# A change to a kernel

A Trainium2 kernel in raw Bass. Each change is traced through the code before it is run; then its result is given, and at the end why.

## The inputs

The reference program's inputs, by name, type and shape:

~~~text
x: float32 [2, 512, 256]
ctx_1024: float32 [2, 1024, 256]
mask_1x1xSxS2_ik0: int32 [1, 1, 512, 1024]
mask_BxSxS2_bk0: bool [2, 512, 1024]
L0_xattn_Wq: float32 [256, 256]
L0_xattn_bq: float32 [256]
L0_xattn_Wk: float32 [256, 256]
L0_xattn_bk: float32 [256]
L0_xattn_Wv: float32 [256, 256]
L0_xattn_bv: float32 [256]
L0_xattn_Wo: float32 [256, 256]
L0_xattn_bo: float32 [256]
L0_ffn_w_red: float32 [256, 16]
L0_ffn_wg: float32 [8, 16]
L0_ffn_W1: float32 [8, 256, 512]
L0_ffn_b1: float32 [8, 512]
L0_ffn_W2: float32 [8, 512, 256]
L0_ffn_b2: float32 [8, 256]
L1_xattn_Wq: float32 [256, 256]
L1_xattn_Wk: float32 [256, 256]
L1_xattn_Wv: float32 [256, 256]
L1_xattn_gq: float32 [256]
L1_xattn_bq: float32 [256]
L1_xattn_gk: float32 [256]
L1_xattn_bk: float32 [256]
L1_xattn_gv: float32 [256]
L1_xattn_bv: float32 [256]
L1_ffn_sg: float32 [704, 256]
L1_ffn_su: float32 [704, 256]
L1_ffn_sd: float32 [256, 704]
L1_ffn_rg: float32 [7, 704, 256]
L1_ffn_ru: float32 [7, 704, 256]
L1_ffn_rd: float32 [7, 256, 704]
L1_ffn_wr: float32 [7, 256]
L1_ffn_rb: float32 [7]
~~~

## The kernel

This version passes the check below. Parts that the changes do not touch are left out, as marked.

~~~python
from contextlib import ExitStack
import concourse.bass as bass
from concourse import mybir
F32 = mybir.dt.float32
BF16 = mybir.dt.bfloat16
I32 = mybir.dt.int32
U32 = mybir.dt.uint32
U8 = mybir.dt.uint8
ALU = mybir.AluOpType
ACT = mybir.ActivationFunctionType
AX = mybir.AxisListType.X
D = 256
H = 16
HD = 16
NB = 2
S = 512
SK = 1024
FK = 256
NT = NB * S // 128
# ... lines 20 to 27 left out
EPS = 1e-5
BIG = -3.0e38
SLOT = 2 * 2 * F1 + NJ1 * D
ROW1 = D + 4
# ... lines 32 to 39 stand in the diff
    def __init__(self, sem, n=0):
        self.sem, self.n = sem, n
    def up(self):
        self.n += 1
        return self.sem, 1
    def now(self):
        return self.sem, self.n
def build(nc, A, out):
    ctx = ExitStack()
    pe, dve, act, pool, sp = nc.tensor, nc.vector, nc.scalar, nc.gpsimd, nc.sync
    made = {}
    def sem(name):
        if name not in made:
            made[name] = ctx.enter_context(nc.semaphore(name))
        return made[name]
    def sb(name, shape, dt):
        return ctx.enter_context(nc.sbuf_tensor(name, shape, dt))
    X = sb("X", [128, NT, D], F32)
    XT = sb("XT", [128, 2, NT * 128], F32)
    CT = sb("CT", [128, 2 * SK], F32)
    CTf = CT[:, 0:1024].rearrange("p (k n) -> p k n", k=2)
    CTg = CT[:, :].rearrange("p (k n) -> p k n", k=2)
    WP = sb("WP", [128, 4, 2, D], F32)
# ... lines 63 to 69 stand in the diff
    XL = VR[:, 2 * F1:2 * F1 + 2 * ROW1].rearrange("p (a n) -> p a n", a=2)
    PR = sb("PR", [128, 4096], F32)
# ... lines 72 to 79 left out
    XN = PR[:, 0:2048].rearrange("p (t c) -> p t c", c=D)
# ... lines 81 to 83 left out
    W = sb("W", [128, 8 * SLOT], F32)
    a0 = 4 * SLOT
    QT = W[:, a0:a0 + 4096].rearrange("p (g n) -> p g n", g=NG)
    KT = W[:, a0 + 4096:a0 + 6144].rearrange("p (g n) -> p g n", g=NG)
    PX = [PR[:, :].rearrange("p (i n) -> p i n", i=8), W[:, a0 + 6144:a0 + 10240].rearrange("p (i n) -> p i n", i=8)]
# ... lines 89 to 95 stand in the diff
    OS = W[:, a0 + 16384:a0 + 17408].rearrange("p (i n) -> p i n", i=2)
    KTg = W[:, a0:a0 + 2048].rearrange("p (k n) -> p k n", k=2)
    QTg = W[:, a0 + 2048:a0 + 3072].rearrange("p (k n) -> p k n", k=2)
# ... lines 99 to 107 left out
    m1i = W[:, 13312:15360].bitcast(U8).rearrange("p (q n) -> p q n", q=8)
    masked1 = sb("masked1", [128, 2, FK], F32)
    mc = [W[:, 6144:6400].rearrange("p (q n) -> p q n", q=1), masked1[:, :, :]]
    mt = [W[:, 6400:6656], W[:, 6656:6912]]
    bsf = W[0:8, a0 + 14336:a0 + 14592]
# ... lines 113 to 115 left out
    b1r = W[0:32, 15360:15488]
# ... lines 117 to 121 left out
    fsum = sb("fsum", [128, 12], F32)
    junk = sb("junk", [128, 1], F32)
    MV = sb("MV", [128, 32, 2], F32)
    ST = sb("ST", [128, 32, 6], F32)
    NW = sb("NW", [128, 5, 32], F32)
# ... lines 127 to 135 left out
    LG = sb("LG", [128, NT, 8], F32)
# ... lines 137 to 155 left out
    wrT = sb("wrT", [16, D], F32)
    ones16 = sb("ones16", [16, 128], F32)
    WGC = sb("WGC", [128, 2, 8], F32)
    wr = sb("wr", [128, 2, E1], F32)
    rbb = sb("rbb", [128, E1], F32)
    wgT = sb("wgT", [16, 8], F32)
# ... lines 162 to 164 left out
    PS = ctx.enter_context(nc.psum_tensor("PS", [128, 8, 512], F32))
# ... lines 166 to 169 left out
    x_v = A["x"].rearrange("(t p) c -> p t c", p=128)
# ... lines 171 to 173 left out
    def bb(ap, n):
        return ap.unsqueeze(len(ap.shape)).to_broadcast(list(ap.shape) + [n])
    def row_bc(ap):
        return ap.rearrange("(a n) -> a n", a=1).to_broadcast([128, ap.shape[0]])
# ... lines 178 to 184 stand in the diff
                   "g_mb": 9, "g_col": 32, "g_wp": 32, "g_ct": 32})
    def at(l, name, n):
        return sem(name), l * LAYER0[name] + n
    def ordered(names):
        return {n: i + 1 for i, n in enumerate(names)}
    NORMS = {True: ordered(["x0_0", "x0_1", "rows0_0", "rows0_1", "keys1", "vals1", "x1_0", "q1_0", "x1_1", "q1_1", "rows1_0",
# ... lines 191 to 194 left out
    COLUMN = {"x0_0": 0, "x0_1": 4, "rows0_0": 8, "rows0_1": 12, "keys1": 16, "vals1": 20, "x1_0": 24, "q1_0": 28, "x1_1": 0,
# ... lines 196 to 200 left out
        after = (["close1", "project1", "rows0_1", "x1_0", "q1_0"], ["rows1_1"])
# ... lines 202 to 255 left out
    def e_bank(use):
        return 3 + (E_USES[use] - 1) % 3
# ... lines 258 to 263 left out
            pe.wait_ge(sem("e_free"), E_USES[use] - 3)
# ... lines 265 to 272 left out
        return sem("e_free"), E_USES[use]
# ... lines 274 to 282 left out
    def freed(bank, ins):
        return ins.then_inc(sem(f"free{bank}"), 1)
    def filled(bank, ins):
        return ins.then_inc(sem(f"full{bank}"), 1)
    def turn4(bank, rows, k):
        for t in range(4):
            m = pe.transpose(PS[:, bank, t * 128:(t + 1) * 128], rows[t][:, k * 128:(k + 1) * 128], ident[:, :])
        return m
    def projected_T(bank, wi, fb, src):
        for k in range(2):
# ... lines 293 to 302 stand in the diff
        return m
    def heads(rows):
        return rows.rearrange("p (h v) -> p h v", v=32)[:, :, 0:HD]
# ... lines 306 to 309 left out
    def projected(bank, j, wi, src, c):
        for k in range(2):
            m = pe.matmul(half(bank, j), src[:, k, c:c + 128], WP[:, wi, k, :], start=(k == 0), stop=(k == 1))
        return m
    own = Steps(sem("dve_own"))
    pool_own = Steps(sem("pool_early"))
    def settle(v, ins):
        ins.then_inc(*v.up())
        dve.wait_ge(*v.now())
# ... lines 319 to 324 left out
        for _ in range(3):
# ... lines 326 to 346 left out
    def statistics(v, name, srcs, fast=True, come=None):
        last = yield from moments(v, COLUMN[name], srcs, come)
        last.then_inc(sem(NORM_SEM[fast]), 1)
        dve.wait_ge(sem(NORM_SEM[fast]), NORMS[fast][name])
    def settle_pool(p, ins):
        ins.then_inc(*p.up())
        pool.wait_ge(*p.now())
    def whole(steps):
        while True:
            try:
                next(steps)
            except StopIteration as end:
                return end.value
    def normal_dve(name, i, dst, src):
        c = COLUMN[name] + i
        return dve.tensor_scalar(dst, src, MV[:, c, 0:1], NW[:, 2, c:c + 1], ALU.subtract, ALU.mult)
    def normal_act(name, i, dst, src):
        c = COLUMN[name] + i
        return act.activation(dst, src, ACT.Identity, bias=NW[:, 4, c:c + 1], scale=NW[:, 2, c:c + 1])
# ... lines 366 to 369 left out
    def load_rows(l):
        for i, n in enumerate(["bv", "bo"] if l == 0 else ["gv", "bv"]):
            sp.dma_start(BC[:, i, :], row_bc(A[f"L{l}_xattn_{n}"])).then_inc(sem("bc"), 16)
# ... lines 373 to 401 left out
        return m
# ... lines 403 to 412 stand in the diff
        settle(v, dve.tensor_reduce(left, c, AX, ALU.add))
        yield
        settle(v, dve.tensor_tensor(u, u, c, ALU.mult))
        settle(v, dve.tensor_reduce(fsum[:, 3:4], u, AX, ALU.add))
        yield
        settle(v, dve.tensor_tensor(some, some, fsum[:, 3:4], ALU.add))
        settle(v, dve.tensor_scalar(some, some, 0.0, None, ALU.is_equal))
        yield
        settle(v, dve.tensor_scalar(left, left, 0.0, None, ALU.is_gt))
        settle(v, dve.tensor_tensor(some, some, left, ALU.mult))
        if n:
            settle(v, dve.tensor_tensor(both, both, some, ALU.mult))
        else:
# ... lines 426 to 445 stand in the diff
        pool.memset(onesb[:, :], 1.0).then_inc(c, 1)
# ... lines 447 to 452 left out
        for dst, pattern in ((iota_e, [[1, 16]]), (iota_j, [[128, 8]]), (iota_t, [[1, TILES1]])):
# ... lines 454 to 456 left out
        pool.memset(NM[:, :, :, :], 0.0).then_inc(c, 1)
# ... lines 458 to 463 stand in the diff
            pool.wait_ge(sem("bias_parts"), 2 * s + 1)
            pool.tensor_tensor(bsf, bsf, bsp[:, s, :], ALU.subtract).then_inc(sem("bias_parts"), 1)
            pool.wait_ge(sem("bias_parts"), 2 * s + 2)
            pool.tensor_copy(bsp[:, s + 1, :], bsf).then_inc(sem("bias_parts"), 1)
# ... lines 468 to 470 left out
        pool.wait_ge(c, CONSTS)
# ... lines 472 to 474 left out
        pool.iota(RB[1][:, 0, R_TOKEN:R_TOKEN + 1].bitcast(I32), pattern=[[0, 1]], base=NB * S, channel_multiplier=1
                  ).then_inc(sem("pads"), 1)
# ... lines 477 to 598 stand in the diff
        dve.wait_ge(sem("vals_ps"), j // 2 + 1)
        dve.tensor_tensor(by_value(VV[:, j, :]), by_head(half(4 + j // 2, j)), by_head(BC[:, 0, :]), ALU.add
                          ).then_inc(sem("vals"), 1)
    def by_value(row):
        return row[:, 0:H * VW].rearrange("p (h v) -> p h v", v=VW)[:, :, 0:HD]
    def dve_wg():
        dve.wait_ge(*m_full("wg"))
# ... lines 606 to 611 stand in the diff
        pool.tensor_tensor(wgq[:, :], wgT[:, :], wgT[:, :], ALU.mult).then_inc(sem("wg_sq"), 1)
# ... lines 613 to 616 left out
        for _ in range(4):
# ... lines 618 to 624 left out
        pool.wait_ge(*at(0, "bc", 32))
        for t in range(NT):
            pool.tensor_tensor(X[:, t, :], X[:, t, :], BC[:, 1, :], ALU.add).then_inc(sem("x_bo"), 1)
    def pe_scores(l, s, i):
        if s == STEPS:
            return
# ... lines 631 to 638 stand in the diff
        for q in range(2):
            c = 512 * b + 128 * (2 * (i // 4) + q)
            m = pe.matmul(PS[:, bank, q * FK:(q + 1) * FK], QT[r:r + 32, g, c:c + 128],
# ... lines 642 to 644 left out
        b, g, i, use = s // 4, s % 4, HEADS_W[k], ("weights", l, s, k)
# ... lines 646 to 648 left out
        bank = e_claim(use)
# ... lines 650 to 707 left out
    def pe_beside(l, n, gap):
# ... lines 709 to 737 left out
        else:
# ... lines 739 to 749 left out
                    turned_heads(e_claim(f"q1t1_{g}"), RB[1], g).then_inc(sem("e_full"), 1)
# ... lines 751 to 767 stand in the diff
        if gap % 2 or len(tops) > 2:
# ... lines 769 to 798 left out
        use = ("top", l, s, i)
# ... lines 800 to 805 left out
        qt = QT[:, s % 4, 512 * (s // 4):512 * (s // 4) + 512]
# ... lines 807 to 812 left out
        dst = OB[:, b, :, 64 * g:64 * (g + 1)].rearrange("p q (j d) -> p q j d", d=HD)
# ... lines 814 to 856 left out
                                 ).then_inc(sem("stats"), 1)
        dve.wait_ge(sem("stats"), NORMS[True][name])
# ... lines 859 to 885 left out
                dve.wait_ge(sem("stats"), NORMS[True]["x1_1"])
# ... lines 887 to 891 left out
                dve.wait_ge(sem("stats"), NORMS[True]["q1_1"])
# ... lines 893 to 897 left out
    def dve_step(l, n, v, late, pieces=None):
        for gap in range(4):
# ... lines 900 to 909 left out
                dve_add_max(l, n + 1)
# ... lines 911 to 918 stand in the diff
        ps = PS[:, m_bank(use), :]
        if hf == 0:
            dve.tensor_reduce(fsum[:, 8 + b:9 + b], ps, AX, ALU.add).then_inc(sem("m_free"), 1)
        else:
            dve.tensor_reduce(fsum[:, 10 + b:11 + b], ps[:, 0:FK], AX, ALU.add).then_inc(sem("counts_own"), 1)
            dve.tensor_copy(masked1[:, b, :], ps[:, FK:2 * FK]).then_inc(sem("m_free"), 1)
    def counts_rest(v, b):
        dve.wait_ge(sem("counts_own"), b + 1)
        dve.wait_ge(*m_freed(f"count{b}_1"))
        settle(v, dve.tensor_tensor(fsum[:, 1 + b:2 + b], fsum[:, 8 + b:9 + b], fsum[:, 10 + b:11 + b], ALU.add))
        yield
        yield from key_counts_rest(v, 1 + b, masked1[:, b, :], mt[1])
    def full_free(bank, use):
        return sem(f"free{bank}"), USES[bank][use]
    def act_weights(l, s, k):
        use = ("weights", l, s, k)
        act.wait_ge(*e_full(use))
        if s >= 2 and k == 0:
            act.wait_ge(*full(6, ("outputs", l, s - 2)))
        act.activation(PX[s % 2][:, HEADS_W[k], :], PS[:, e_bank(use), :], ACT.Exp).then_inc(sem("e_free"), 1)
    def act_take_out(l, s):
# ... lines 940 to 942 left out
        for bank in banks:
# ... lines 944 to 956 left out
        act.wait_ge(sem("stats"), NORMS[fast][name])
# ... lines 958 to 961 left out
        act.wait_ge(sem("stats"), NORMS[fast][name])
# ... lines 963 to 975 left out
    def act_beside(l, n, gap):
# ... lines 977 to 984 left out
        else:
            if (n, gap) == X1_ROWS:
                act.wait_ge(sem("stats"), NORMS[True]["x1_1"])
# ... lines 988 to 996 left out
                                   ).then_inc(sem("e_free"), 1)
            if (n, gap) == Q1_ROWS:
                act.wait_ge(sem("stats"), NORMS[True]["q1_1"])
# ... lines 1000 to 1002 left out
            for g in range(NG):
# ... lines 1004 to 1010 stand in the diff
# ... lines 1011 to 1019 left out
    def pe_general(l):
# ... lines 1021 to 1036 left out
        for b in range(NB):
            pe.wait_ge(*at(l, "g_ct", 16 * (b + 1)))
            for c in range(3):
                src = CTg[:, :, c * 512:(c + 1) * 512] if c < 2 else XT[:, :, b * 512:(b + 1) * 512]
                wi = 0 if c < 2 else 2
# ... lines 1042 to 1102 left out
        dve.wait_ge(*((sem("bc"), 32) if l == 0 else (sem("g1_bc"), 32)))
# ... lines 1104 to 1109 left out
        bc = [BC[:, i, :].rearrange("p (h d) -> p h d", d=HD) for i in range(2)]
# ... lines 1111 to 1216 left out
                    sp.dma_start(MUg, A["mask1"][b, qb * 128:(qb + 1) * 128, :]).then_inc(sem("g_mask"), 16)
# ... lines 1218 to 1231 left out
        l, t0, nt, n, bank = ROUTINGS[u]
# ... lines 1233 to 1241 left out
        l, t0, nt, n, bank = ROUTINGS[u]
        ts = slice(t0, t0 + nt)
        lg, m1, m2 = LG[:, ts, 0:n], rs[:, 0, ts], rs[:, 1, ts]
# ... lines 1245 to 1262 left out
        l, t0, nt, n, bank = ROUTINGS[u]
# ... lines 1264 to 1269 left out
        l, t0, nt, n, bank = ROUTINGS[u]
# ... lines 1271 to 1284 left out
        l, t0, nt, n, bank = ROUTINGS[u]
# ... lines 1286 to 1295 left out
        l, t0, nt, n, bank = ROUTINGS[u]
# ... lines 1297 to 1320 left out
        l, t0, nt, n, bank = ROUTINGS[2]
# ... lines 1322 to 1355 left out
        l, t0, nt, n, bank = ROUTINGS[u]
# ... lines 1357 to 1379 left out
        def turn_x(i):
            pe.wait_ge(sem(f"xl{i % 4}"), 16 * (i // 4 + 1))
            if i:
                pe.wait_ge(sem("xs_ready"), i)
            for k in range(2):
                m = pe.transpose(PS[:, 2, k * 128:(k + 1) * 128], XL0[i % 4][:, k * 128:(k + 1) * 128], ident[:, :])
            m.then_inc(sem("x_turned"), 1)
        def up(i):
            pe.wait_ge(sem("xs_ready"), i + 1)
            if i < E0:
                pe.wait_ge(*at(0, f"w_{i}", 32))
            if i > 1:
                pe.wait_ge(sem("gelu"), NJ0 * (i - 1))
            for j in range(NJ0):
                if j == NJ0 // 2:
                    half(i, "up")
                for k in range(2):
                    o = expert(i) + k * F0 + j * 128
                    m = pe.matmul(PS[:, up_bank(i), j * 128:(j + 1) * 128], W[:, o:o + 128], XS0[:, i % 2, k, :],
                                  start=(k == 0), stop=(k == 1))
            m.then_inc(sem("up"), 1)
# ... lines 1401 to 1431 left out
            act.wait_ge(sem("up"), i + 1)
# ... lines 1433 to 1446 left out
                dve.wait_ge(sem("up"), i - 1)
# ... lines 1448 to 1562 left out
        gate, up, rest = UPS_BANKS[r % 2]
        for bank, blocks, mark in ((gate, (0, 128, 256, 384), "up_g"), (up, (640, 768, 896, 1024), "up_u"),
                                   (rest, (512, 1280, 1152), "up_x")):
# ... lines 1566 to 1586 left out
        gate, up, rest = UPS_BANKS[r % 2]
# ... lines 1588 to 1596 left out
        gate, up, rest = UPS_BANKS[r % 2]
# ... lines 1598 to 1613 left out
    def start_fast_dve():
# ... lines 1615 to 1627 stand in the diff
        e.wait_ge(sem("over"), 1)
# ... lines 1629 to 1641 left out
    def fast_pe():
        for s in range(4, 8):
            pe_step(0, s)
        ranks_pe(0).then_inc(sem("ranks"), 1)
        pe_outputs(0, 7, 1)
        pe.wait_ge(sem("wp_0"), 16)
        for j in range(4):
            m = projected(j // 2, j, 0, CTf, KCOLS[j])
            if j % 2:
                m.then_inc(sem("nk_ps"), 1)
        pe_turn_out(0, 7)
        pe.wait_ge(*at(1, "wp_1", 16))
# ... lines 1654 to 1662 left out
        def mid(i):
# ... lines 1664 to 1666 left out
                logits_pe(0, 4, 4, 5).then_inc(sem("logits_ps"), 1)
            elif i == 4:
                ranks_pe(1).then_inc(sem("ranks"), 1)
            elif i == 13:
                pe.wait_ge(sem("wp_2"), 16)
                project_batch("q1_0", "x1_0", 2, 0)
            elif i == 15:
                claim(7, "q1t0_2")
                filled(7, turned_heads(7, RB[0], 2))
                pe.wait_ge(*at(1, "qt", 1))
                turned_heads(5, RB[0], 3).then_inc(sem("q_ps"), 1)
        def first_maxima(i, part):
            if (i, part) == (15, "up"):
                pe.wait_ge(*at(1, "qt", 1))
# ... lines 1681 to 1703 left out
                turned_heads(5, RB[0], i - 7).then_inc(sem("k_ps"), 1)
# ... lines 1705 to 1710 left out
                turned_heads(5, RB[0], 0).then_inc(sem("q_ps"), 1)
# ... lines 1712 to 1732 left out
        pe.wait_ge(sem("again_xt"), 2)
# ... lines 1734 to 1739 left out
        pe.wait_ge(sem("again_xt"), 2 + NG)
        for n in range(12):
            g, i = n // 8, n % 8
            pe.wait_ge(sem("again_xt"), 2 + NG + n + (n > 9))
# ... lines 1744 to 1747 left out
                pe.wait_ge(sem("again_xt"), 2 + NG + n + 1)
# ... lines 1749 to 1754 left out
        pe.wait_ge(sem("again_xt"), 2 + NG + 13)
# ... lines 1756 to 1780 left out
    def fast_dve():
# ... lines 1782 to 1805 left out
        def beside(i):
# ... lines 1807 to 1832 left out
            elif i == 9:
                settle(v, dve.tensor_scalar(masked1[:, :, :], masked1[:, :, :], 0.0, -1.0e30, ALU.is_equal, ALU.mult))
# ... lines 1835 to 1841 stand in the diff
                whole(statistics(v, "x1_0", rows_of(0)))
                for j in range(2):
                    normal_dve("x1_0", j, OB[:, 0, j, :], X[:, j, :]).then_inc(sem("x1_rows"), 1)
            elif i == 12:
                dve_xt("x1_0", 0)
            elif i == 13:
# ... lines 1848 to 1850 left out
                normal_dve("q1_0", 2, heads(RB[0][:, 2, :]), by_head(half(7, 2))).then_inc(*v.up())
# ... lines 1852 to 1858 stand in the diff
        fork(dve, 1, v)
    def again_dve(v):
# ... lines 1861 to 1869 left out
        dve.tensor_copy(XT[:, 1, 0:512], PS[:, 7, :]).then_inc(sem("again_xt"), 1)
        dve.wait_ge(sem("again_q"), 1)
        whole(statistics(v, "q1_0", [half(6 + j // 2, j) for j in range(4)], "again"))
        dve.wait_ge(sem("again_xt"), 2 + NG)
        turns = 2 + NG
        for n in range(12):
            g, i = n // 8, n % 8
            if n == 10:
                turns += 1
                dve.wait_ge(sem("again_turned"), turns)
                qt = QT[:, 0, 0:512]
                dve.tensor_tensor(qt, qt, PS[:, 7, :], ALU.add).then_inc(sem("again_xt"), 1)
# ... lines 1882 to 1885 left out
                              ).then_inc(sem("again_xt"), 1)
    def second_dve(v):
# ... lines 1888 to 1892 left out
        for s in range(8):
            late = begun if s < X1_ROWS[0] + 1 and s < 2 else rows_early() if s == 6 else norm
# ... lines 1895 to 1923 left out
    def fast_act():
# ... lines 1925 to 1933 left out
        def beside(i):
# ... lines 1935 to 1939 left out
                act.wait_ge(sem("stats"), NORMS[True]["keys1"])
# ... lines 1941 to 1944 left out
                act.wait_ge(sem("stats"), NORMS[True]["vals1"])
                for j in range(4):
                    normal_act("vals1", j, NV[:, j, :], NV[:, j, :]).then_inc(sem("nv_rows"), 1)
            elif i == 11:
                act.wait_ge(sem("stats"), NORMS[True]["x1_0"])
                for j in (2, 3):
                    normal_act("x1_0", j, OB[:, 0, j, :], X[:, j, :]).then_inc(sem("x1_rows"), 1)
            elif i == 12:
                act_xt("x1_0", (6,), 0)
            elif i == 13:
                act.wait_ge(sem("stats"), NORMS[True]["q1_0"])
                act.wait_ge(sem("pads"), 3)
# ... lines 1957 to 1973 stand in the diff
        act.wait_ge(sem("stats_again"), 1)
        for i in range(4):
            normal_act("rows0_0", i, OB[:, 0, i, :], X[:, i, :]).then_inc(sem("again_rows"), 1)
        ffn0_act(OVER, nothing)
        act.wait_ge(sem("stats_again"), 2)
        for i in range(4):
            normal_act("x1_0", i, OB[:, 0, i, :], X[:, i, :]).then_inc(sem("again_rows"), 1)
        act.wait_ge(sem("again_turned"), 1)
        act.activation(XT[:, 0, 0:512], PS[:, 6, :], ACT.Copy).then_inc(sem("again_xt"), 1)
        act.wait_ge(sem("stats_again"), 3)
        for j in range(4):
# ... lines 1985 to 1991 stand in the diff
# ... lines 1992 to 2027 left out
    def experts_sp(ntile):
# ... lines 2029 to 2032 left out
        sp.dma_start(xs[0:ntile * 128, :].rearrange("(t p) c -> p t c", p=128),
                     pad.unsqueeze(1).to_broadcast([128, ntile, D])).then_inc(sem("xz"), 16)
        sp.dma_start(out[NB * S:, :], pad).then_inc(sem("begun"), 16)
# ... lines 2036 to 2042 stand in the diff
# ... lines 2043 to 2051 left out
        sp.wait_ge(sem("stats"), NORMS[True]["q1_0"])
# ... lines 2053 to 2078 left out
                turn4(6 + k, [OB[:, b, j, :] for j in range(4)], k).then_inc(sem("turned"), 1)
# ... lines 2080 to 2091 left out
    def general_dve():
# ... lines 2093 to 2095 left out
        dve.wait_ge(*e_freed(("weights", 0, 3, 7)))
# ... lines 2097 to 2102 stand in the diff
        def front(l, b):
            whole(statistics(v, f"rows{l}_{b}", rows_of(b), False))
# ... lines 2105 to 2124 left out
            dve.tensor_copy(XT[:, 1, 512 * b:512 * b + 512], PS[:, 7, :]).then_inc(sem("xt"), 1)
# ... lines 2126 to 2145 left out
            act.activation(XT[:, 0, 512 * b:512 * b + 512], PS[:, 6, :], ACT.Copy).then_inc(sem("xt"), 1)
# ... lines 2147 to 2160 left out
        pool.wait_ge(sem("stats"), NORMS[False]["rows1_0"])
# ... lines 2162 to 2191 left out
            def turn_x(r):
                pe.wait_ge(sem(f"xl1_{r % 2}"), 16 * (r // 2 + 1))
                if r:
                    pe.wait_ge(sem("xs1_ready"), r)
                for k in range(2):
                    m = pe.transpose(PS[:, 7, k * 128:(k + 1) * 128], XL[:, r % 2, k * 128:(k + 1) * 128], ident[:, :])
                m.then_inc(sem("x1_turned"), 1)
# ... lines 2199 to 2295 left out
def column_constants(i, np):
    def spread(x):
        c = np.zeros((NG, 4, 32), np.float32)
        c[:, :, 0:HD] = x
        return c.reshape(NG, 128).T
    def row(r, x):
        c = np.zeros((NG, 4, 32), np.float32)
        c[:, :, r] = x
# ... lines 2304 to 2311 stand in the diff
    a = {
        "x": c(i["x"]).reshape(NB * S, D),
        "ctxT": c(i["ctx_1024"].transpose(2, 0, 1)).reshape(D, NB * SK),
        "mask0": c(i["mask_1x1xSxS2_ik0"]).reshape(S, SK),
        "mask1": c(i["mask_BxSxS2_bk0"]),
# ... lines 2317 to 2326 stand in the diff
        a[n] = c(i[n])
# ... lines 2328 to 2330 left out
    whole = F1 // 128 * 128
# ... lines 2332 to 2351 left out
~~~

## The check

Each version is built for the chip and then run in the instruction-level simulator with its race detector on. The run must end, and the outputs must be finite and agree with the reference within bounds. A version can fail by a data race, a semaphore race, a deadlock, NaN or inf, wrong values, a read of memory that it has not written, or a refusal by the build. The simulator fills memory that was never written with NaN and refuses most reads of bytes that still belong to an earlier tile. The race detector takes semaphore waits and drains, with what follows from them, as order. Queue order serves between TensorE's matmuls and transposes, except in the row-tile case below; on another engine it does not order a compute instruction's write after an earlier compute instruction's read, whatever the distance. It also counts as data races, when nothing orders them, two engines on one PSUM bank and 32-partition quadrant, reads included; two matmuls from different row tiles of one tiling mode into one bank and quadrant; and two Pool instructions in which different Q7 cores both read or both write the same 16 partitions, the cores being counted from each operand's start partition. A wait on an engine's compute instruction covers its earlier compute instructions. Most reads of SBUF or PSUM bytes last written under another tensor's name are refused, padding included.

## Change 1, to the kernel above

~~~diff
--- before.py
+++ after.py
@@ -32,8 +32,9 @@
 R_TOKEN, R_GATE, R_MORE, R_FIRST = D, D + 1, D + 2, D + 3
 EXP0 = 2 * F0 + NJ0 * D
 NG = 4
-ROW_MAX, ROW_MASK = HD, HD + 1
-COLS = 11
+ROW_MAX, ROW_MASK = HD + 1, HD + 3
+C_COMPACT, C_MASK, C_MAX, C_GQ, C_BQ, C_GK, C_BK = range(7)
+COLS = 7
 MAGIC = float(0x5F3759DF)
 CONSTS = 12
 class Steps:
@@ -63,7 +64,7 @@
     BC = sb("BC", [128, 2, D], F32)
     col = sb("col", [128, 4, 2], F32)
     cols = sb("cols", [128, COLS, NG], F32)
-    cb = sb("cb", [128, 5, NG], F32)
+    cb = sb("cb", [128, 4, NG], F32)
     VR = sb("VR", [128, 8 * VT], F32)
     VV = VR[:, :].rearrange("p (t v) -> p t v", v=VT)
     UC1 = VR[0:64, 0:256].rearrange("p (a n) -> p a n", a=2)
@@ -89,7 +90,7 @@
     NM = W[:, a0 + 10240:a0 + 11264].rearrange("p (i q n) -> p i q n", i=2, q=4)
     RB = [W[:, o:o + 2048].rearrange("p (t c) -> p t c", c=32 * H) for o in (a0 + 7168, a0 + 14336)]
     RW = W[:, a0 + 11264:a0 + 12288].rearrange("p (t c) -> p t c", c=D)
-    WH = W[:, 7168:9216].rearrange("p (i k n) -> p i k n", i=2, k=2)
+    CP = W[:, a0 + 6144:a0 + 9216].rearrange("p (i f n) -> p i f n", i=3, f=2)
     NV = W[:, a0 + 11264:a0 + 12288].rearrange("p (t c) -> p t c", c=D)
     mval0 = W[:, a0 + 11264:a0 + 11520]
     OB = W[:, a0 + 12288:a0 + 14336].rearrange("p (i q c) -> p i q c", i=2, c=D)
@@ -178,7 +179,7 @@
     def pair(p):
         return PS[:, 2 * p:2 * p + 2, :]
     KCOLS = [128 * j for j in range(4)]
-    LAYER0 = {"xn": 8, "xt": 4, "turned": 4, "kt": 4, "qt": 8, "q_ps": 8, "k_ps": 4, "masked": 4, "wp_1": 16, "bc": 32,
+    LAYER0 = {"xn": 8, "xt": 4, "turned": 4, "kt": 48, "qt": 80, "q_ps": 4, "k_ps": 2, "masked": 16, "wp_1": 16, "bc": 32,
               "rows": 8}
     LAYER0.update({f"w_{e}": 32 for e in range(8)})
     LAYER0.update({"g_asked": 2 * (8 + 4 * (2 * H + 3)), "g_answered": 2 * (8 + 4 * (2 * H + 3)), "g_exp": 8 * H, "g_mask": 128,
@@ -293,10 +294,6 @@
             m = pe.matmul(PS[:, bank, :], WP[:, wi, k, fb * 128:(fb + 1) * 128], src[:, k, :],
                           start=(k == 0), stop=(k == 1))
         return m
-    def projected_heads(bank, wi, g, src):
-        for k in range(2):
-            m = pe.matmul(PS[:, bank, :], WH[:, wi, k, 128 * g:128 * (g + 1)], src[:, k, :], start=(k == 0), stop=(k == 1))
-        return m
     def turned_heads(bank, rows, g):
         for t in range(4):
             m = pe.transpose(PS[:, bank, t * 128:(t + 1) * 128], rows[:, t, 128 * g:128 * (g + 1)], ident[:, :])
@@ -403,10 +400,10 @@
     def key_counts_pe(b, mu):
         key_counts_half(6, b, mu, 0)
         return key_counts_half(7, b, mu, 1)
-    def key_counts_dve(n, c, mark6, mark7):
+    def key_counts_dve(n, c):
         flat = PS[:, 6:8, :].rearrange("p a n -> p (a n)")
-        dve.tensor_reduce(fsum[:, n:n + 1], flat[:, 0:3 * FK], AX, ALU.add).then_inc(mark6[0], 1)
-        dve.tensor_copy(c, flat[:, 3 * FK:SK]).then_inc(mark7[0], 1)
+        dve.tensor_reduce(fsum[:, n:n + 1], flat[:, 0:3 * FK], AX, ALU.add).then_inc(sem("counted"), 1)
+        dve.tensor_copy(c, flat[:, 3 * FK:SK]).then_inc(sem("counted"), 1)
     def key_counts_rest(v, n, c, u):
         some, left, both = fsum[:, n:n + 1], fsum[:, 4 + n:5 + n], fsum[:, 7:8]
         dve.tensor_scalar(u, c, -1.0, 512.0, ALU.mult, ALU.add).then_inc(*v.up())
@@ -426,20 +423,49 @@
             settle(v, dve.tensor_copy(both, some))
         if n == 2:
             dve.tensor_copy(flags[:, 0:1], both).then_inc(sem("flag"), 1)
-    def mask_keys(l, g):
-        val = mval0.unsqueeze(1).to_broadcast([128, NB, FK]) if l == 0 else masked1[:, :, :]
+    def mask_keys(g):
         kt = KT[:, g, :].rearrange("p (b n) -> p b n", b=NB)
-        dve.scalar_tensor_tensor(kt, val, cols[:, 10, 0:1], kt, ALU.mult, ALU.add).then_inc(sem("masked"), 1)
+        dve.scalar_tensor_tensor(kt, masked1[:, :, :], cols[:, C_MASK, 0:1], kt, ALU.mult, ALU.add).then_inc(sem("masked"), 1)
+    def compact(kind, f):
+        return sem("compact"), NG + 2 * kind + f + 1
+    def spread(dst, kind, r, f=None):
+        if f is None:
+            return sp.dma_start(dst[0:128:2, r::2, :], CP[64 * r:64 * r + 64, kind, :, :])
+        return sp.dma_start(dst[0:128:2, 2 * f + r, :], CP[64 * r:64 * r + 64, kind, f, :])
     def sp_start():
         sp.dma_start(X[:, 0:4, :], x_v[:, 0:4, :]).then_inc(sem("x0"), 16)
-        sp.dma_start(WH[:, 1, :, :], A["L0_xattn_WqH"].rearrange("(k p) n -> p k n", p=128)).then_inc(sem("wh1"), 16)
-        sp.dma_start(X[:, 4:8, :], x_v[:, 4:8, :]).then_inc(sem("x1"), 16)
         mask0 = A["mask0"].rearrange("(q p) n -> p q n", p=128)
         for i in range(2):
             sp.dma_start(m0i[:, 2 * i:2 * i + 2, :], mask0[:, 2 * i:2 * i + 2, :]).then_inc(sem(f"m0_{i}"), 16)
+        sp.dma_start(X[:, 4:8, :], x_v[:, 4:8, :]).then_inc(sem("x1"), 16)
+        load_rows(0)
+        sp.wait_ge(sem("consts"), CONSTS + 1)
+        sp.wait_ge(*compact(0, 1))
+        for r in range(2):
+            spread(KT, 0, r).then_inc(sem("kt"), 16)
+        sp.wait_ge(*compact(1, 0))
+        spread(QT[:, :, 0:512], 1, 0, 0).then_inc(sem("kt"), 16)
+        spread(QT[:, :, 0:512], 1, 1, 0).then_inc(sem("qt"), 16)
+        sp.wait_ge(sem("counted"), 1)
+        sp.dma_start(KT[ROW_MASK:128:32, :, :].rearrange("p g (b n) -> p (g b) n", n=FK),
+                     mval0[0:4, :].unsqueeze(1).to_broadcast([4, NG * NB, FK])).then_inc(sem("masked"), 16)
+        sp.wait_ge(*compact(1, 1))
+        for r in range(2):
+            spread(QT[:, :, 0:512], 1, r, 1).then_inc(sem("qt"), 16)
+        sp.dma_start(m1i, A["mask1"].rearrange("b (q p) n -> p (b q) n", p=128)).then_inc(sem("m1"), 16)
         load_proj(0, 3)
-        load_rows(0)
-        sp.dma_start(m1i, A["mask1"].rearrange("b (q p) n -> p (b q) n", p=128)).then_inc(sem("m1"), 16)
+        small_loads()
+        sp.wait_ge(*compact(2, 1))
+        for r in range(2):
+            spread(QT[:, :, 512:1024], 2, r).then_inc(sem("qt"), 16)
+    def small_loads():
+        sp.dma_start(wgT[:, :], A["L0_ffn_wgT"]).then_inc(sem("small2"), 16)
+        sp.dma_start(bsf, A["L0_ffn_b2"]).then_inc(sem("small"), 16)
+        sp.dma_start(b1r, A["L0_ffn_b1"].rearrange("e (j n) -> (e j) n", n=128)).then_inc(sem("small2"), 16)
+        sp.dma_start(wrT[:, :], A["L0_ffn_w_redT"]).then_inc(sem("small2"), 16)
+        sp.dma_start(wr[:, :, :], A["L1_ffn_wrT"].rearrange("(k p) g -> p k g", p=128),
+                     allow_slow_non_contiguous=True).then_inc(sem("small2"), 16)
+        sp.dma_start(rbb[:, :], row_bc(A["L1_ffn_rb"])).then_inc(sem("small2"), 16)
     def pool_start():
         c = sem("consts")
         pool.memset(ident[:, :], 0.0).then_inc(c, 1)
@@ -458,6 +484,10 @@
         pool.memset(BSZ, 0.0).then_inc(c, 1)
         pool.wait_ge(c, CONSTS - 1)
         pool.memset(iota_j[:, 0:1], -1.0).then_inc(c, 1)
+        pool.wait_ge(sem("col"), 16)
+        kt = KT[:, :, :].rearrange("p g n -> p (g n)")
+        pool.tensor_copy(kt, cols[:, C_MAX, 0:1].to_broadcast([128, NG * NB * FK])).then_inc(sem("consts"), 1)
+        deviations_pool(pool_own, "x0_1", 4)
         pool.wait_ge(sem("small"), 16)
         pool.tensor_copy(bsp[:, 0, :], bsf).then_inc(sem("bias_parts"), 1)
         for s in range(2):
@@ -477,122 +507,127 @@
     def act_start():
         act.dma_start(cols[:, :, :], A["cols"]).then_inc(sem("col"), 16)
         load_keys0()
-        act.dma_start(wgT[:, :], A["L0_ffn_wgT"]).then_inc(sem("small2"), 16)
-        act.dma_start(bsf, A["L0_ffn_b2"]).then_inc(sem("small"), 16)
-        act.dma_start(b1r, A["L0_ffn_b1"].rearrange("e (j n) -> (e j) n", n=128)).then_inc(sem("small2"), 16)
-        act.dma_start(wrT[:, :], A["L0_ffn_w_redT"]).then_inc(sem("small2"), 16)
-        act.dma_start(wr[:, :, :], A["L1_ffn_wrT"].rearrange("(k p) g -> p k g", p=128),
-                      allow_slow_non_contiguous=True).then_inc(sem("small2"), 16)
-        act.dma_start(rbb[:, :], row_bc(A["L1_ffn_rb"])).then_inc(sem("small2"), 16)
+        act.wait_ge(sem("consts"), 10)
+        act.wait_ge(sem("col"), 16)
+        zeros = NM[:, :, :, :].rearrange("p i q n -> p (i q n)")
+        for g in range(NG):
+            act.activation(QT[:, g, :], zeros, ACT.Identity, bias=cols[:, C_MASK, 0:1]).then_inc(sem("compact"), 1)
+        for f in range(2):
+            act.wait_ge(*at(0, "k_ps", f + 1))
+            act.activation(CP[:, 0, f, :], PS[:, f, :], ACT.Identity, bias=cols[:, C_COMPACT, 2 + f:3 + f]
+                           ).then_inc(sem("compact"), 1)
         act.wait_ge(sem("stats"), NORMS[True]["x0_0"])
         for i in (2, 3):
             normal_act("x0_0", i, XN[:, i, :], X[:, i, :]).then_inc(sem("xn"), 1)
         act.wait_ge(*at(0, "turned", 1))
-        act.activation(XT[:, 0, 0:512], PS[:, 6, :], ACT.Copy).then_inc(sem("xt"), 1)
+        act.activation(XT[:, 0, 0:512], PS[:, 2, :], ACT.Copy).then_inc(sem("xt"), 1)
         act.wait_ge(sem("col_bias"), 1)
-        for g in range(NG):
-            keys_out(0, g, g)
+        for f in range(2):
+            queries_compact(f, f)
         act.wait_ge(sem("stats"), NORMS[True]["x0_1"])
         for i in (2, 3):
             normal_act("x0_1", i, XN[:, 4 + i, :], X[:, 4 + i, :]).then_inc(sem("xn"), 1)
-        for g in range(NG):
-            queries_out(0, g, g).then_inc(sem("qt"), 1)
         act.wait_ge(*at(0, "turned", 3))
-        act.activation(XT[:, 0, 512:1024], PS[:, 6, :], ACT.Copy).then_inc(sem("xt"), 1)
+        act.activation(XT[:, 0, 512:1024], PS[:, 3, :], ACT.Copy).then_inc(sem("xt"), 1)
         act.wait_ge(sem("m1"), 16)
         mask_cast(0, 2)
-        for g in range(NG):
-            queries_out(0, 4 + g, 3 + g).then_inc(sem("qt"), 1)
-            if g < 2:
-                mask_cast(2 + g, 3 + g)
+        for f in range(2):
+            queries_compact(2 + f, 3 + f)
+            mask_cast(2 + f, 3 + f)
+    def queries_compact(n, bank):
+        act.wait_ge(*at(0, "q_ps", n + 1))
+        f = n % 2
+        act.activation(CP[:, 1 + n // 2, f, :], PS[:, bank, :], ACT.Identity, bias=cb[:, 0, f:f + 1], scale=0.25
+                       ).then_inc(sem("compact"), 1)
     def mask_cast(q0, q1):
         for q in range(q0, q1):
             act.activation(mu1[:, q, :], m1i[:, q, :], ACT.Copy).then_inc(sem("mu1"), 1)
     def load_keys0():
-        act.dma_start(WH[:, 0, :, :], A["L0_xattn_WkH"].rearrange("(k p) n -> p k n", p=128)).then_inc(sem("wh0"), 16)
+        act.dma_start(WP[:, 0, :, :], A["L0_xattn_WkT"].rearrange("(k p) n -> p k n", p=128)).then_inc(sem("wh0"), 16)
         for b in range(NB):
             act.dma_start(CTf[:, :, b * FK:(b + 1) * FK], ctx_v[:, :, b, SK - FK:SK]).then_inc(sem("ct"), 16)
         act.dma_start(WP[:, 1, :, :], A["L0_xattn_WvT"].rearrange("(k p) n -> p k n", p=128)).then_inc(sem("wp_1"), 16)
-    def keys_out(l, g, bank):
-        act.wait_ge(*at(l, "k_ps", g + 1))
-        act.activation(KT[:, g, :], PS[:, bank, :], ACT.Identity, bias=cb[:, (1, 4)[l], g:g + 1],
-                       scale=cols[:, (2, 8)[l], g:g + 1]).then_inc(sem("kt"), 1)
-    def queries_turned(l, b, g, bank):
-        return act.activation(QT[:, g, 512 * b:512 * b + 512], PS[:, bank, :], ACT.Identity, bias=cb[:, (0, 3)[l], g:g + 1],
-                              scale=cols[:, 0, g:g + 1] if l == 0 else cb[:, 2, g:g + 1])
-    def queries_out(l, n, bank):
-        act.wait_ge(*at(l, "q_ps", n + 1))
-        return queries_turned(l, n // 4, n % 4, bank)
+        act.dma_start(WP[:, 2, :, :], A["L0_xattn_WqT"].rearrange("(k p) n -> p k n", p=128)).then_inc(sem("wh0"), 16)
+    def keys_out(g, bank):
+        act.wait_ge(*at(1, "k_ps", g + 1))
+        act.activation(KT[:, g, :], PS[:, bank, :], ACT.Identity, bias=cb[:, 3, g:g + 1], scale=cols[:, C_GK, g:g + 1]
+                       ).then_inc(sem("kt"), 1)
+    def queries_turned(b, g, bank):
+        return act.activation(QT[:, g, 512 * b:512 * b + 512], PS[:, bank, :], ACT.Identity, bias=cb[:, 2, g:g + 1],
+                              scale=cb[:, 1, g:g + 1])
+    def queries_out(n, bank):
+        act.wait_ge(*at(1, "q_ps", n + 1))
+        return queries_turned(n // 4, n % 4, bank)
     def pe_start():
-        def keys(g):
-            projected_heads(g, 0, g, CTf).then_inc(sem("k_ps"), 1)
-        def turn_x(b):
-            pe.wait_ge(*at(0, "xn", 4 * b + 4))
-            for k in range(2):
-                turn4(6 + k, [XN[:, 4 * b + j, :] for j in range(4)], k).then_inc(sem("turned"), 1)
-        pe.wait_ge(sem("consts"), CONSTS)
-        turn_x(0)
+        def values_pair(j0):
+            for j in (j0, j0 + 1):
+                m = projected(4 + j // 2, j, 1, CTf, KCOLS[j])
+            m.then_inc(sem("vals_ps"), 1)
         pe.wait_ge(sem("wh0"), 16)
         pe.wait_ge(sem("ct"), 32)
-        for g in range(NG):
-            keys(g)
-        pe.wait_ge(sem("wh1"), 16)
+        for f in range(2):
+            projected_T(f, 0, f, CTf).then_inc(sem("k_ps"), 1)
+        pe.wait_ge(*at(0, "wp_1", 16))
+        values_pair(0)
+        pe.wait_ge(sem("consts"), CONSTS)
+        pe.wait_ge(*at(0, "xn", 4))
+        for k in range(2):
+            turn4(2 + k, [XN[:, j, :] for j in range(4)], k).then_inc(sem("turned"), 1)
+        pe.wait_ge(*compact(0, 1))
+        pe.wait_ge(sem("wh0"), 32)
         pe.wait_ge(*at(0, "xt", 2))
-        for g in range(NG):
-            pe.wait_ge(*at(0, "kt", g + 1))
-            projected_heads(g, 1, g, XT[:, :, 0:512]).then_inc(sem("q_ps"), 1)
+        projected_T(0, 2, 0, XT[:, :, 0:512]).then_inc(sem("q_ps"), 1)
         pe.wait_ge(sem("mu0"), 2)
         key_counts_pe(0, mu0).then_inc(sem("count"), 1)
-        pe.wait_ge(*at(0, "wp_1", 16))
-        for j in range(4):
-            m = projected(4 + j // 2, j, 1, CTf, KCOLS[j])
-            if j % 2:
-                m.then_inc(sem("vals_ps"), 1)
-        pe.wait_ge(sem("counted"), 2)
-        turn_x(1)
-    def queries_second(g):
-        if g == 0:
+        projected_T(1, 2, 1, XT[:, :, 0:512]).then_inc(sem("q_ps"), 1)
+        values_pair(2)
+    def turn_second():
+        pe.wait_ge(*at(0, "xn", 8))
+        pe.wait_ge(sem("counted"), 3)
+        for k, bank in ((0, 3), (1, 6)):
+            turn4(bank, [XN[:, 4 + j, :] for j in range(4)], k).then_inc(sem("turned"), 1)
+    def queries_second(f):
+        if f == 0:
             pe.wait_ge(*at(0, "xt", 4))
-        if g in (1, 2):
-            pe.wait_ge(sem("vals"), 2 * g)
-        projected_heads(3 + g, 1, g, XT[:, :, 512:1024]).then_inc(sem("q_ps"), 1)
+        else:
+            pe.wait_ge(sem("vals"), 2)
+        projected_T(3 + f, 2, f, XT[:, :, 512:1024]).then_inc(sem("q_ps"), 1)
     def dve_start():
         v = own
         dve.wait_ge(sem("col"), 16)
-        dve.tensor_tensor(cb[:, 0, :], cols[:, 4, :], cols[:, 0, :], ALU.mult).then_inc(*v.up())
-        dve.tensor_tensor(cb[:, 1, :], cols[:, 5, :], cols[:, 2, :], ALU.mult).then_inc(*v.up())
-        dve.tensor_scalar(cb[:, 2, :], cols[:, 6, :], 0.25, None, ALU.mult).then_inc(*v.up())
-        dve.tensor_scalar(cb[:, 3, :], cols[:, 7, :], 0.25, None, ALU.mult).then_inc(*v.up())
-        settle(v, dve.tensor_tensor(cb[:, 4, :], cols[:, 9, :], cols[:, 3, :], ALU.add))
-        dve.tensor_tensor(cb[:, 0, :], cb[:, 0, :], cols[:, 1, :], ALU.add).then_inc(*v.up())
-        dve.tensor_tensor(cb[:, 3, :], cb[:, 3, :], cols[:, 1, :], ALU.add).then_inc(*v.up())
+        dve.tensor_scalar(cb[:, 1, :], cols[:, C_GQ, :], 0.25, None, ALU.mult).then_inc(*v.up())
+        dve.tensor_scalar(cb[:, 2, :], cols[:, C_BQ, :], 0.25, None, ALU.mult).then_inc(*v.up())
+        dve.tensor_tensor(cb[:, 3, :], cols[:, C_BK, :], cols[:, C_MAX, :], ALU.add).then_inc(*v.up())
         dve.wait_ge(*v.now())
-        dve.tensor_tensor(cb[:, 1, :], cb[:, 1, :], cols[:, 3, :], ALU.add).then_inc(sem("col_bias"), 1)
+        dve.tensor_tensor(cb[:, 2, :], cb[:, 2, :], cols[:, C_MASK, :], ALU.add).then_inc(*v.up())
+        dve.tensor_scalar(cb[:, 0, :], cols[:, C_COMPACT, :], 0.25, None, ALU.mult).then_inc(sem("col_bias"), 1)
         settle(v, dve.memset(VR[:, 0:4 * VT], 1.0))
         settle(v, dve.memset(ones16[:, :], 1.0))
-        for b in range(NB):
-            name = f"x0_{b}"
-            dve.wait_ge(sem(f"x{b}"), 16)
-            whole(statistics(v, name, [X[:, 4 * b + t, :] for t in range(4)]))
-            for i in (0, 1):
-                normal_dve(name, i, XN[:, 4 * b + i, :], X[:, 4 * b + i, :]).then_inc(sem("xn"), 1)
-            if b == 0:
-                dve.wait_ge(*at(0, "turned", 2))
-                dve.tensor_copy(XT[:, 1, 0:512], PS[:, 7, :]).then_inc(sem("xt"), 1)
+        dve.wait_ge(sem("x0"), 16)
+        whole(statistics(v, "x0_0", [X[:, t, :] for t in range(4)]))
+        for i in (0, 1):
+            normal_dve("x0_0", i, XN[:, i, :], X[:, i, :]).then_inc(sem("xn"), 1)
         for i in range(2):
             dve.wait_ge(sem(f"m0_{i}"), 16)
             dve.tensor_scalar(mu0[:, 2 * i:2 * i + 2, :], m0i[:, 2 * i:2 * i + 2, :], 0.0, None, ALU.not_equal
                               ).then_inc(sem("mu0"), 1)
+        dve.wait_ge(*at(0, "turned", 2))
+        dve.tensor_copy(XT[:, 1, 0:512], PS[:, 3, :]).then_inc(sem("xt"), 1)
+        dve.wait_ge(sem("x1"), 16)
+        for t in range(4):
+            dve.bn_stats(ST[:, COLUMN["x0_1"] + t, :], X[:, 4 + t, :]).then_inc(*v.up())
+        dve.wait_ge(*v.now())
+        for t in range(COLUMN["x0_1"], COLUMN["x0_1"] + 4):
+            dve.bn_aggr(MV[:, t, :], ST[:, t, :]).then_inc(sem("aggregated"), 1)
+        values(0)
+        values(1)
         dve.wait_ge(sem("count"), 1)
-        key_counts_dve(0, mc[0][:, 0, :], (sem("counted"), 1), (sem("counted"), 2))
-        dve.wait_ge(sem("counted"), 2)
-        whole(key_counts_rest(v, 0, mc[0][:, 0, :], mt[0]))
-        dve.wait_ge(sem("consts"), CONSTS)
-        settle(v, dve.tensor_scalar(mval0, mc[0][:, 0, :], 0.0, -1.0e30, ALU.is_equal, ALU.mult))
-        dve.wait_ge(*at(0, "kt", 4))
-        mask_keys(0, 0)
-        dve.wait_ge(*at(0, "turned", 4))
-        dve.tensor_copy(XT[:, 1, 512:1024], PS[:, 7, :]).then_inc(sem("xt"), 1)
+        dve.tensor_scalar(mval0, PS[:, 7, FK:2 * FK], 0.0, -1.0e30, ALU.is_equal, ALU.mult).then_inc(sem("counted"), 1)
+        key_counts_dve(0, mc[0][:, 0, :])
+        dve.wait_ge(sem("stats"), NORMS[True]["x0_1"])
+        dve.wait_ge(sem("aggregated"), 4)
+        for i in (0, 1):
+            normal_dve("x0_1", i, XN[:, 4 + i, :], X[:, 4 + i, :]).then_inc(sem("xn"), 1)
     def values(j):
         if j == 0:
             dve.wait_ge(*at(0, "bc", 32))
@@ -606,6 +641,20 @@
         ps = PS[:, m_bank("wg"), :]
         dve.tensor_copy(b1c[:, :], ps[:, 24:56]).then_inc(sem("b1"), 1)
         dve.tensor_copy(wgs[:, :, :].rearrange("p a e -> p (a e)"), ps[:, 0:24]).then_inc(sem("m_free"), 1)
+    def deviations_pool(p, name, n):
+        c = slice(COLUMN[name], COLUMN[name] + 4)
+        less, b, y, t, shift = (NW[:, i, c] for i in range(5))
+        pool.wait_ge(sem("aggregated"), n)
+        pool.tensor_scalar(less, MV[:, c, 0], -1.0, None, ALU.mult).then_inc(*p.up())
+        settle_pool(p, pool.tensor_scalar(b, MV[:, c, 1], EPS, None, ALU.add))
+        settle_pool(p, pool.tensor_scalar(y.bitcast(I32), b.bitcast(I32), -0.5, MAGIC, ALU.mult, ALU.add))
+        for _ in range(3):
+            settle_pool(p, pool.tensor_tensor(t, y, y, ALU.mult))
+            settle_pool(p, pool.tensor_tensor(t, t, b, ALU.mult))
+            settle_pool(p, pool.tensor_scalar(t, t, -0.5, 1.5, ALU.mult, ALU.add))
+            settle_pool(p, pool.tensor_tensor(y, y, t, ALU.mult))
+        pool.wait_ge(sem("stats"), NORMS[True][name] - 1)
+        pool.tensor_tensor(shift, less, y, ALU.mult).then_inc(sem("stats"), 1)
     def early_pool():
         p = pool_own
         pool.wait_ge(sem("small2"), 80)
@@ -631,8 +680,8 @@
         b, g, use = s // 4, s % 4, ("top", l, s, i)
         r = 32 * (i % 4)
         if i == 0:
-            if l == 0:
-                pe.wait_ge(*at(0, "masked", min(s, 3) + 1))
+            if l == 0 and s:
+                pe.wait_ge(*at(0, "qt", 48 if s < 4 else 80))
             elif s > 3:
                 pe.wait_ge(*e_freed(f"q1t1_{g}"))
         bank = m_claim(use)
@@ -751,17 +800,21 @@
             if (n, gap) == (7, 1):
                 turn_rows(1, 0)
     def pe_first():
-        pe.wait_ge(*at(0, "qt", 4))
+        pe.wait_ge(*at(0, "kt", 48))
+        pe.wait_ge(*at(0, "masked", 16))
+        pe.wait_ge(*compact(1, 1))
         for i in range(8):
             pe_scores(0, 0, i)
-            if i % 2:
-                queries_second(i // 2)
+            if i == 1:
+                turn_second()
+            elif i in (5, 7):
+                queries_second(i // 2 - 2)
         pe_scores(0, 1, 0)
         pe_scores(0, 1, 1)
         pe_turn_max(0, 0)
         pe_scores(0, 1, 2)
         pe_scores(0, 1, 3)
-        pe.wait_ge(*at(0, "qt", 8))
+        pe.wait_ge(*compact(2, 1))
         pe.wait_ge(sem("vals"), 4)
     def pe_pairs(l, n, gap):
         tops = tops_of(l, n, gap)
@@ -911,8 +964,6 @@
             for _ in range(pieces[gap] if pieces else 0):
                 next(late, None)
             dve_beside(l, n, gap)
-        if (l, n) == (0, 0):
-            mask_keys(0, 3)
     def dve_counts(b, hf):
         use = f"count{b}_{hf}"
         dve.wait_ge(*m_full(use))
@@ -1004,7 +1055,7 @@
                 if (n, gap) == LATE_HEADS[g]:
                     use = f"q1t1_{g}"
                     act.wait_ge(*e_full(use))
-                    queries_turned(1, 1, g, e_bank(use)).then_inc(sem("e_free"), 1)
+                    queries_turned(1, g, e_bank(use)).then_inc(sem("e_free"), 1)
             if (n, gap) == (7, 1):
                 rows_taken_act(1, 0)
     def act_step(l, n):
@@ -1615,13 +1666,14 @@
         v = own
         dve_start()
         def beside(i):
-            if i < 4:
-                values(i)
-            if i in (5, 6):
-                mask_keys(0, i - 4)
+            if i == 1:
+                dve.wait_ge(*at(0, "turned", 4))
+                dve.tensor_copy(XT[:, 1, 512:1024], PS[:, 6, :]).then_inc(sem("xt"), 1)
+            elif i in (3, 5):
+                values(2 + i // 4)
         dve_first(0, beside)
         for s in range(4):
-            late = counts_rest(v, s - 2) if s > 1 else iter(())
+            late = counts_rest(v, s - 2) if s > 1 else key_counts_rest(v, 0, mc[0][:, 0, :], mt[0]) if s == 0 else iter(())
             dve_step(0, s, v, late)
             whole(late)
     def fork(e, i, v=None):
@@ -1835,7 +1887,7 @@
             elif i == 10:
                 for n in range(3):
                     dve.wait_ge(*at(1, "kt", n + 1))
-                    mask_keys(1, n)
+                    mask_keys(n)
             elif i == 11:
                 dve.wait_ge(sem("kept"), 16)
                 whole(combine(v, 0))
@@ -1852,7 +1904,7 @@
                 freed(7, normal_dve("q1_0", 3, heads(RB[0][:, 3, :]), by_head(half(7, 3))))
             elif i == 14:
                 dve.wait_ge(*at(1, "kt", 4))
-                mask_keys(1, 3)
+                mask_keys(3)
             elif i == 15:
                 dve_first(1, nothing)
         ffn0_dve(MAIN, beside)
@@ -1957,17 +2009,17 @@
                 normal_act("q1_0", 0, heads(RB[0][:, 0, :]), by_head(half(6, 0))).then_inc(sem("q1_half"), 1)
                 freed(6, normal_act("q1_0", 1, heads(RB[0][:, 1, :]), by_head(half(6, 1))))
             elif i == 14:
-                queries_out(1, 0, 5).then_inc(sem("qt"), 1)
+                queries_out(0, 5).then_inc(sem("qt"), 1)
                 act.wait_ge(*full(6, "q1t0_1"))
-                freed(6, queries_turned(1, 0, 1, 6))
+                freed(6, queries_turned(0, 1, 6))
             elif i == 15:
                 act.wait_ge(*full(7, "q1t0_2"))
-                freed(7, queries_turned(1, 0, 2, 7))
+                freed(7, queries_turned(0, 2, 7))
                 act.wait_ge(*at(1, "q_ps", 2))
-                queries_turned(1, 0, 3, 5).then_inc(sem("qt"), 1)
+                queries_turned(0, 3, 5).then_inc(sem("qt"), 1)
                 gates_act(1)
             if 7 <= i < 11:
-                keys_out(1, i - 7, 5)
+                keys_out(i - 7, 5)
         ffn0_act(MAIN, beside)
         fork(act, 2)
     def again_act():
@@ -1985,7 +2037,7 @@
             normal_act("q1_0", j, heads(RB[0][:, j, :]), by_head(half(6 + j // 2, j))).then_inc(sem("again_rows"), 1)
         for g in range(NG):
             act.wait_ge(sem("again_turned"), 3 + g)
-            queries_turned(1, 0, g, (5, 2, 0, 1)[g]).then_inc(sem("again_xt"), 1)
+            queries_turned(0, g, (5, 2, 0, 1)[g]).then_inc(sem("again_xt"), 1)
     def second_act():
         stored(act, TILES0)
         for s in range(8):
@@ -2036,7 +2088,7 @@
         sp.dma_start(xs1.rearrange("(t p) c -> p t c", p=128),
                      RB[1][:, 0, 0:ROW1].unsqueeze(1).to_broadcast([128, TILES1, ROW1])).then_inc(sem("wz"), 16)
     def fast_sp():
-        sp.wait_ge(*at(0, "qt", 8))
+        sp.wait_ge(*at(0, "q_ps", 4))
         load_proj(1, 0)
         load_proj(1, 2)
         sp.wait_ge(sem("vals"), 4)
@@ -2097,6 +2149,7 @@
         dve.wait_ge(sem("outputs_half"), 1)
         dve.wait_ge(sem("bs"), 16)
         dve.wait_ge(sem("x_bo"), NT)
+        dve.wait_ge(*at(0, "qt", 80))
         dve.memset(junk[:, :], 0.0).then_inc(sem("g_start"), 1)
         dve.wait_ge(sem("g_start"), 1)
         dve_general(0, v)
@@ -2304,8 +2357,9 @@
         return c.reshape(NG, 128).T
     def vector(n):
         return spread(np.asarray(i[n]).reshape(NG, 4, HD))
-    kinds = [spread(0.25), row(ROW_MASK, 1.0), spread(1.0), row(ROW_MAX, -1.0), vector("L0_xattn_bq"), vector("L0_xattn_bk"),
-             vector("L1_xattn_gq"), vector("L1_xattn_bq"), vector("L1_xattn_gk"), vector("L1_xattn_bk"), row(ROW_MASK, 1.0)]
+    compact = np.concatenate([np.asarray(i[n], np.float32).reshape(2, 128) for n in ("L0_xattn_bq", "L0_xattn_bk")]).T
+    kinds = [compact, row(ROW_MASK, 1.0), row(ROW_MAX, -1.0), vector("L1_xattn_gq"), vector("L1_xattn_bq"), vector("L1_xattn_gk"),
+             vector("L1_xattn_bk")]
     return np.ascontiguousarray(np.stack(kinds, 1))
 def laid_out(i, np):
     c = np.ascontiguousarray
@@ -2317,10 +2371,6 @@
     }
     for n in ("Wq", "Wk", "Wv", "Wo"):
         a[f"L0_xattn_{n}T"] = c(i[f"L0_xattn_{n}"].T)
-    for n in ("Wq", "Wk"):
-        w = np.zeros((D, H, 32), np.float32)
-        w[:, :, 0:HD] = i[f"L0_xattn_{n}"].T.reshape(D, H, HD)
-        a[f"L0_xattn_{n}H"] = w.reshape(D, 32 * H)
     for n in ("L0_xattn_bq", "L0_xattn_bk", "L0_xattn_bv", "L0_xattn_bo", "L0_ffn_W1",
               "L0_ffn_b1", "L0_ffn_W2", "L0_ffn_b2", "L1_xattn_Wq", "L1_xattn_Wk", "L1_xattn_Wv", "L1_xattn_gq",
               "L1_xattn_bq", "L1_xattn_gk", "L1_xattn_bk", "L1_xattn_gv", "L1_xattn_bv", "L1_ffn_rb"):
~~~

### Trace

1. Hunks in order.
 - ROW_MAX becomes 17, ROW_MASK 19, with C_* names, COLS 7 and cb with 4 kinds.
 - WH goes. CP appears at W[a0+6144:a0+9216].
 - LAYER0: kt 48, qt 80, q_ps 4, k_ps 2, masked 16. projected_heads goes.
 - key_counts_dve uses "counted". mask_keys serves layer 1 only. compact, spread and a new sp_start arrive.
 - Small loads move to SP. Pool fills KT and computes the x0_1 deviations.
 - ACT fills QT and writes CP. WkT and WqT loads both count "wh0".
 - PE start, turn_second, queries_second, DVE start, and the pe_scores and pe_first waits change.
 - beside(i) and late work are rearranged. Layer-1 calls lose their l. fast_sp waits q_ps 4, general_dve waits qt 80.
 - Host constants follow.

2. Does the row mapping hold? CP has 128 rows, 8 heads of 16, for each f. `spread` moves CP[64r:64r+64] (4 heads, 64 rows) to partitions 0:128:2, so dim d of a head lands on row 2d, and g = 2f + r. `dst[0:128:2, r::2, :]` with f = 0, 1 gives g = r, r+2. Rows 17 and 19 are odd and so untouched. Layer 1 keeps rows 0..15 with 17 and 19 beyond them. The mapping holds.

3. Are the constant rows present? KT is filled by `pool.tensor_copy(kt, cols[:, C_MAX, 0:1]...)`, -1 on row 17. SP waits consts 13 before spreading into KT. QT is filled by ACT with C_MASK, 1 on row 19, from NM. The NM memset stands directly before BSZ, which is the 11th constant, so `wait_ge(consts, 10)` covers it. KT rows 19, 51, 83, 115 come by DMA from mval0 after "counted" 1, shape [4, 8, 256] on both sides. Every row has a writer.

4. Scaling. cb[0] is 0.25*compact bias, with scale 0.25 on PSUM; cb[0][:, f] uses columns 0..1 (bq), and keys use columns 2..3 (bk). The concatenation of two [2,128] arrays transposed gives [128,4] = bq f0, f1, bk f0, f1. This agrees.

5. compact counts: ACT raises 4 for QT, 5 and 6 for keys, 7 and 8 for the first queries, 9 and 10 for the second. compact(0,1) = 4+0+1+1 = 6, compact(1,0) = 7, compact(1,1) = 8, compact(2,1) = 10. One engine raises it, in order, so each wait has one meaning.

6. PSUM banks at the start. Keys take 0, 1; the first x transpose 2, 3. Values take 4, 5. Queries return to 0, 1 after compact(0,1), when ACT has read both key banks. Counts use 6, 7. turn_second takes 3 and 6 after "counted" 3: mval0 raises 1, the reduce 2, the copy 3, so bank 6 is read out. Bank 3 was read by DVE before xt 2, waited on. queries_second(0) writes bank 3 after xt 4, and (1) bank 4 after vals 2. No clash shows here.

7. Now "wh0". load_keys0 issues on the ACT queue
`act.dma_start(WP[:, 0, :, :], A["L0_xattn_WkT"]...).then_inc(sem("wh0"), 16)`, then two "ct" loads, then "wp_1", then
`act.dma_start(WP[:, 2, :, :], A["L0_xattn_WqT"]...).then_inc(sem("wh0"), 16)`. There is no wait among the five. PE does `pe.wait_ge(sem("wh0"), 16)`, `pe.wait_ge(sem("ct"), 32)` and reads WP[:, 0] in projected_T. Can the WqT load supply part of that 16? The Trainium skill's DMA page says a DMA increments through up to 16 engines that finish independently, that completion is not FIFO per issuing engine, and that two DMAs in flight on one semaphore let an intermediate threshold pass before the first has landed. With 12 of WkT and 4 of WqT, the wait of 16 opens while four engines' share of WkT is missing. Before the change the second weight load had its own "wh1". The wait can be met by different increments: a semaphore race.

8. Does "qt" have the same shape? Its increments are kind 1 f0 r1 (16), kind 1 f1 r0 and r1 (48), then the kind 2 pair (80). SP sends the kind 2 pair after compact(2,1) only, with no wait for the first three. PE waits 48 at `pe_scores(0, 1, 0)`, after both queries_second calls, which is all that the later pair needs from PE. The pair may therefore be in flight at that wait. It may be a second mixed threshold, met later than the first.

9. "kt" takes three DMAs and the first wait asks for all 48. "small2" takes five, waited at 80. "ct" asks for 32 of 32. "masked" is a lone 16. These totals are unambiguous.

10. CP against PX[1]. PX[1] is W[a0+6144:a0+10240], 512 columns a slot. CP kind 2 is a0+8192..a0+9216, exactly PX[1] slots 4 and 5. act_weights at s = 1 writes all eight slots, and its printed waits are e_full, plus the outputs for s >= 2. The reader is the kind 2 DMA, finished only by qt 80. PE asks for 80 at `s < 4 else 80`, that is scores of s = 4. pe_first already does s = 1 heads 0..3, so scores run about one and a half steps ahead and s = 4 begins around step 2, after the weights of s = 1. pe_first's compact(2,1) proves that CP was written, not read. tops_of is left out, so the exact gap is unseen, but the printed lines show no order: a likely data race, later in the run.

11. XN and deviations. Pool's deviations_pool waits aggregated 4, raised by the DVE bn_aggr set. It raises "stats" after waiting for the previous number, and DVE and ACT wait for x0_1. DVE waits aggregated 4 as well before reading MV. Its Pool steps are settled one by one; `less` is waited on with the next settle. Closed.

12. Weighing. The start has a certain ambiguity at wh0 >= 16, on the first PE instruction's path; qt >= 48 may repeat it, and CP under PX[1] comes after as a data race. If same-queue DMAs counted as ordered, the last would remain. No deadlock or wrong constant was found. The forecast is a semaphore race first, at the "wh0" wait.

Verdict before the run: it fails with a semaphore race (chance of passing: 9 in 100).

### Result

The version failed with a semaphore race.

~~~text
SemaphoreRace: PE (I-50) waits for semaphore $102 wh0 >= 16, which can be met by Activation (I-685) (incremented it to 16) and also by Activation (I-689) (incremented it to 32): on hardware the wait may pass after either.
~~~

## Trying a fix

Step 7 found it: Activation I-685 (WkT) and I-689 (WqT) share `wh0`, so PE I-50's wait for 16 is ambiguous. WqT must be issued after WkT lands. Waiting for all 80 of `qt` before step-1 scores also removes step 8's threshold of 48 and closes step 10's likely CP race.

~~~diff
--- before.py
+++ after.py
@@ -548,4 +548,5 @@
             act.dma_start(CTf[:, :, b * FK:(b + 1) * FK], ctx_v[:, :, b, SK - FK:SK]).then_inc(sem("ct"), 16)
         act.dma_start(WP[:, 1, :, :], A["L0_xattn_WvT"].rearrange("(k p) n -> p k n", p=128)).then_inc(sem("wp_1"), 16)
+        act.wait_ge(sem("wh0"), 16)
         act.dma_start(WP[:, 2, :, :], A["L0_xattn_WqT"].rearrange("(k p) n -> p k n", p=128)).then_inc(sem("wh0"), 16)
     def keys_out(g, bank):
@@ -682,5 +683,5 @@
         if i == 0:
             if l == 0 and s:
-                pe.wait_ge(*at(0, "qt", 48 if s < 4 else 80))
+                pe.wait_ge(*at(0, "qt", 80))
             elif s > 3:
                 pe.wait_ge(*e_freed(f"q1t1_{g}"))
~~~

WqT's increments come after WkT's sixteen, which PE's first wait counts, so 16 and 32 each have one meaning and no semaphore is added. The wait for `qt` 80 counts all five spreads and precedes the weights of step 1, so PX[1] follows the reads of CP. Neither wait closes a cycle: both `queries_second` calls precede the second. The left-out reuse of W and possible other early waits are the remaining risk. Chance of passing: 73 in 100.

The patched version passed the check.

The run passed; it was not run on a chip. The patch cures the `wh0` fault but orders more than needed: "WqT must be issued after WkT lands" is false, since a semaphore of its own would do, as `wh1` did before. Given up are the overlap of the two weight loads, ACT's freedom to fill QT before WkT has landed, and PE's freedom to begin step 1 at `qt` 48. The run does not prove that the `qt` hunk was needed.

## Why change 1 failed

The rule that decides the case is that a wait must have one meaning. Another DMA's increment that it does not count, but that could supply part of the value waited for, has to be ordered after the wait, or after the increments that it does count. The Trainium skill's DMA page agrees: completion is not FIFO per issuing engine, so the later load could supply part of the 16. Before the change the two loads had `wh0` and `wh1`, each waited at 16.

The trace in hindsight. The forecast was right, and step 7 decided it. The message also settles step 12's reservation about same-queue DMAs for this pair: the check does not count the increments of these two loads, issued with no wait between them, as ordered by their queue.

Step 8's `qt` threshold of 48 is not settled. The failing run ended at `wh0`, and the patched version no longer waits at 48. `load_proj`, on SP between those loads, is left out.

Step 10's overlap recounts correctly: CP kind 2 is columns a0+8192 to a0+9216, slots 4 and 5 of PX[1]. The failing run shows no such race. In the patched version PE waits for `qt` 80 before the scores of step 1, hence before the weights whose results ACT writes to PX[1]. Step 10's lead of "about one and a half steps" rested in part on the left-out `tops_of`.

To carry over. When a change moves DMA loads onto a shared semaphore, check every wait below the full total. If a later load's increments are ordered neither after that wait nor after the increments that it counts, the threshold does not show that the first load has landed, even on the same issuing queue. In the patched version WqT may be in flight at PE's wait for 16, and the wait still has one meaning, because WqT is issued only after WkT's sixteen increments.
